# A change to a kernel

A Trainium2 kernel in raw Bass. Each change is traced through the code before it is run; then its result is given, and at the end why.

## The inputs

From the reference program:

~~~python
kernel_name = 'mk_decoder_postln_d2_seqx_r4_061b62'
~~~

The reference program's inputs, by name, type and shape:

~~~text
x: float32 [8, 256, 256]
ctx_1024: float32 [8, 256, 256]
L0_attn_norm1_w: float32 [256]
L0_attn_norm1_b: float32 [256]
L0_attn_wq: float32 [256, 256]
L0_attn_bq: float32 [256]
L0_attn_wk: float32 [256, 256]
L0_attn_bk: float32 [256]
L0_attn_wv: float32 [256, 256]
L0_attn_bv: float32 [256]
L0_attn_wg: float32 [256, 256]
L0_attn_bg: float32 [256]
L0_attn_wo: float32 [256, 256]
L0_attn_bo: float32 [256]
L0_attn_gn_w: float32 [256]
L0_attn_gn_b: float32 [256]
L0_attn_norm2_w: float32 [256]
L0_attn_norm2_b: float32 [256]
L0_attn_w_in: float32 [256, 1364]
L0_attn_b_in: float32 [1364]
L0_attn_w_out: float32 [682, 256]
L0_attn_b_out: float32 [256]
L0_xattn_w_q: float32 [256, 256]
L0_xattn_b_q: float32 [256]
L0_xattn_w_k: float32 [256, 256]
L0_xattn_b_k: float32 [256]
L0_xattn_w_v: float32 [256, 256]
L0_xattn_b_v: float32 [256]
L0_xattn_w_o: float32 [256, 256]
L0_xattn_b_o: float32 [256]
L0_ffn_W_r: float32 [256, 256]
L0_ffn_W_k: float32 [256, 256]
L0_ffn_W_v: float32 [256, 256]
L0_ffn_mu_r: float32 [256]
L0_ffn_mu_k: float32 [256]
L1_attn_W_qkv: float32 [256, 768]
L1_attn_b_qkv: float32 [768]
L1_attn_W_out: float32 [256, 256]
L1_attn_b_out: float32 [256]
L1_attn_rel_emb_k: float32 [129, 16]
L1_attn_rel_emb_v: float32 [129, 16]
L1_xattn_igate_w: float32 [4, 768]
L1_xattn_igate_b: float32 [4]
L1_xattn_fgate_w: float32 [4, 768]
L1_xattn_fgate_b: float32 [4]
L1_xattn_out_w: float32 [256]
L1_ffn_w_q: float32 [256, 2048]
L1_ffn_bn_gamma: float32 [2048]
L1_ffn_bn_beta: float32 [2048]
L1_ffn_keys: float32 [8, 64, 2, 128]
L1_ffn_down_embed: float32 [4096, 256]
L1_ffn_up_embed: float32 [4096, 256]
~~~

## The kernel

This version passes the check below. Parts that the changes do not touch are left out, as marked.

~~~python
import math
from contextlib import ExitStack
import concourse.bass as bass
from concourse import mybir
import numpy as np
P = 128
BATCHES = 8
SEQ = 256
D = 256
DC = D // P
TT = SEQ // P
HEADS = 16
HD = D // HEADS
GROUPS = 4
# ... lines 15 to 63 left out
def turn(pe, dst, src, ident):
    for t in range(TT):
        for c in range(DC):
            last = pe.transpose(dst[:, c, t * P:t * P + P], src[:, t, c * P:c * P + P], ident[:])
    return last
def project(pe, dst, wt, src):
    for c in range(DC):
        last = pe.matmul(dst, wt[:, c], src[:, c, :], start=c == 0, stop=c == DC - 1)
    return last
def by_token(pe, dst, src, wt):
    for t in range(TT):
        for c in range(DC):
            last = pe.matmul(dst[:, t, :], src[:, c, t * P:t * P + P], wt[:, c, :],
# ... lines 77 to 93 left out
def retention_layer(nc, mem, bank, ident, room, ident_in, x_in, x_out, w, nb):
# ... lines 95 to 101 left out
    XS = 4
    UNITS = GROUPS * nb
# ... lines 104 to 149 left out
    STEPS = range(-3, UNITS + 10)
    def unit(k):
        return k if 0 <= k < UNITS else None
# ... lines 153 to 573 left out
    def scores_read(engine):
        engine.wait_ge(s_mm, 4 * UNITS)
    def far_taken(engine):
        engine.wait_ge(far_ready, 4 * UNITS)
    def sums_taken(engine):
        engine.wait_ge(rU_ready, UNITS)
# ... lines 580 to 587 left out
def cross_attention_layer(nc, mem, bank, ident, room, before, x_out, w, nb):
# ... lines 589 to 594 left out
    XS = 5
    RING = 6
    UNITS = GROUPS * nb
# ... lines 598 to 604 left out
    xin, cT, xT = sb("xin", [XS, TT, D]), sb("cT", [2, DC, SEQ]), room(12288, 2, DC, SEQ)
# ... lines 606 to 629 left out
    STEPS = range(-4, UNITS + 10)
    def unit(k):
        return k if 0 <= k < UNITS else None
# ... lines 633 to 707 left out
    def scalar(act):
# ... lines 709 to 717 left out
        for s in STEPS:
# ... lines 719 to 724 left out
            if (b := x_turn_of(s)) is not None:
# ... lines 726 to 728 left out
                nc.scalar.activation(xT[:, b % 2], tiles(work), ACT.Copy).then_inc(xT_ready, 1)
# ... lines 730 to 805 left out
    def tensor(pe):
# ... lines 807 to 828 left out
        def second(U):
            b = U // GROUPS
            pe.wait_ge(nmx_placed[b % 2], GROUPS * 16 * (b // 2 + 1))
            for t in range(TT):
                for r in range(4):
# ... lines 834 to 836 left out
                    if t == 0 and r >= 2:
                        pe.wait_ge(max_taken, min(4 * (U + 5) + r - 1, 4 * UNITS))
# ... lines 839 to 886 left out
        def project_q(b, m):
# ... lines 888 to 890 left out
            for g in range(DC):
                last = project(pe, tiles(work)[:, g], wq[:, :, g * P:g * P + P], xT[:, b % 2])
# ... lines 893 to 949 left out
    def sums_taken(engine):
        engine.wait_ge(oU_ready, UNITS)
    return programs, dict(take_x=take_x, held=XS, give_x=give_x, ring_taken=ring_taken, work_taken=work_taken,
                          sums_taken=sums_taken)
def channel_mix_layer(nc, mem, bank, ident, before, x_out, w, nb):
    XS = 4
    UNITS = GROUPS * nb
# ... lines 957 to 1087 left out
    def tensor(pe):
        yield
        for s in STEPS:
            if (b := batch(s)) is not None:
# ... lines 1092 to 1094 left out
                if b == 0:
                    before["ring_taken"](pe, UNITS)
# ... lines 1097 to 1106 left out
            if (b := batch(s + 2)) is not None:
                pe.wait_ge(x_loaded[b % XS], 16 * (b // XS + 1))
                if b < 2:
                    before["ring_taken"](pe, UNITS - 1)
# ... lines 1111 to 1122 left out
def relative_attention_layer(nc, mem, bank, ident, room, yout, ident_in, x_in, x_out, w, nb):
# ... lines 1124 to 1134 left out
    UNITS = GROUPS * nb
# ... lines 1136 to 1144 left out
    XS = 6
    xin, xT = sb("xin", [XS, TT, D]), sb("xT", [2, DC, SEQ])
# ... lines 1147 to 1175 left out
    STEPS = range(-5, UNITS + 7)
    def unit(k):
        return k if 0 <= k < UNITS else None
# ... lines 1179 to 1276 left out
    def scalar(act, beside):
# ... lines 1278 to 1294 left out
        for s in STEPS:
            if (b := x_turn_of(s - 1)) is not None:
# ... lines 1297 to 1299 left out
                nc.scalar.activation(xT[:, b % 2], tiles(bank[0]), ACT.Copy).then_inc(xT_ready, 1)
# ... lines 1301 to 1439 left out
    def tensor(pe, beside):
# ... lines 1441 to 1449 left out
        def scores(U, s):
# ... lines 1451 to 1465 left out
            last_table = min(U + 1, UNITS - 1)
# ... lines 1467 to 1540 left out
        def all_read(s):
            if (n := min(s + 4, UNITS)) >= 1:
                pe.wait_ge(qr_act, 2 * n)
                pe.wait_ge(qr_dve, 2 * n)
            if (n := min(s + 2, UNITS)) >= 1:
                pe.wait_ge(summed_ready, 4 * n)
        for s in STEPS:
# ... lines 1548 to 1574 left out
            if (b := project_of(s)) is not None:
# ... lines 1576 to 1579 left out
                for k, wt, done in ((0, wq, q_mm), (1, wk, k_mm)):
                    for g in range(DC):
                        last = project(pe, tiles(bank[k])[:, g], wt[:, :, g * P:g * P + P], xT[:, b % 2])
# ... lines 1583 to 1585 left out
                by_token(pe, tiles(bank[2]), xT[:, b % 2], wv).then_inc(v_mm, 1)
# ... lines 1587 to 1604 left out
    def table_saved(engine):
        for k in range(2):
            engine.wait_ge(qr_saved[k], 16 * (UNITS // 2))
    def bias_read(engine):
        engine.wait_ge(summed_ready, 4 * UNITS)
    def probs_taken(engine, k):
        engine.wait_ge((pT_act, pT_dve)[k], 2 * UNITS)
    def dist_taken(engine):
        engine.wait_ge(wT_act, UNITS)
    def turned_read(engine):
        engine.wait_ge(values_mm, UNITS)
# ... lines 1616 to 1618 left out
def mlstm_layer(nc, front, bank, ident, room, before, later, x_out, w, nb):
    NH, DH = 4, 64
    HP = NH // 2
    R = NH * nb
    HW = DH + 1
    UNITS = HP * nb
# ... lines 1625 to 1643 left out
    xT = room(8192, nb, DC, SEQ)
# ... lines 1645 to 1675 left out
    percol_mm, percol_ready, d_mm, decay_ready = (sem("percol_mm"), sem("percol_ready"), sem("d_mm"),
                                                  sem("decay_ready"))
# ... lines 1678 to 1684 left out
    STEPS = range(-1, UNITS + 6)
    def unit(k):
        return k if 0 <= k < UNITS else None
# ... lines 1688 to 1701 left out
    def d_bank(U, k):
        return bank[HP * (U % 2) + k]
# ... lines 1704 to 1810 left out
    def scalar(act, beside):
        yield
        def keep_x(b):
            act.wait_ge(turned, b + 1)
            nc.scalar.activation(xT[:, b], tiles(turn_bank(b)), ACT.Copy).then_inc(xT_act, 1)
# ... lines 1816 to 1841 left out
        for s in STEPS:
            if (U := unit(s + 1)) is not None:
# ... lines 1844 to 1847 left out
                for k in range(HP):
                    row = NH * b + HP * pair + k
                    for t, cut in enumerate((slice(0, 256), slice(256, SPAN))):
                        last = nc.scalar.activation(decay[:, U % 2, k, cut], d_bank(U, k)[:, cut], ACT.Exp,
                                                    bias=percol[:, 0, t, row:row + 1])
                last.then_inc(decay_ready, 1)
# ... lines 1854 to 1866 left out
    def vector(dve, beside):
        dve.wait_ge(gates_loaded, 16 * len(gate_loads))
        def keep_x(b):
            dve.wait_ge(turned, b + 1)
            dve.tensor_copy(xT[:, b], tiles(turn_bank(b))).then_inc(xT_dve, 1)
# ... lines 1872 to 1908 left out
        for s in STEPS:
            if (U := unit(s)) is not None:
                dve.wait_ge(decay_ready, U + 1)
# ... lines 1912 to 1959 left out
    def tensor(pe, beside):
# ... lines 1961 to 1965 left out
                else:
                    pe.wait_ge(x_loaded[0], 16 * (nb - 3))
                x = xin[:, b]
            else:
                x = before["result"](pe, b)
            if b < 2:
                before["probs_taken"](pe, b)
            else:
                pe.wait_ge((xT_act, xT_dve)[b % 2], b // 2)
            turn(pe, tiles(turn_bank(b)), x, ident).then_inc(turned, 1)
        def add_lines(wide, b, src, first, last):
            at = GW * (b % 4)
            for k in range(DC):
                done = pe.matmul(bank[6][at:at + GW, SEQ:2 * SEQ], wide[:, k, b // 4], src[:, k],
                                 start=first and k == 0, stop=last and k == DC - 1)
            return done
        def lines_of_context(b):
            if b == 0:
                pe.wait_ge(consts, 1)
                before["dist_taken"](pe)
                pe.wait_ge(c_loaded, 16 * nb)
            add_lines(w_c, b, cT[:, b], b < 4, False)
        def lines_of_x(b):
            pe.wait_ge((xT_act, xT_dve)[b % 2], b // 2 + 1)
            done = add_lines(w_x, b, xT[:, b], False, b >= 4)
            if b == nb - 1:
                done.then_inc(lines_mm, 1)
        for k in range(FRONT):
            for b in ((0, 1), (2,), (3,), (4, 5), (), (), ())[k]:
                turn_x(b)
            for b in ((), (), (), (0, 1, 2), (3, 4, 5), (6, 7), ())[k]:
                lines_of_context(b)
            if k == 5:
                turn_x(nb - 2)
            for b in ((), (), (), (), (), (0, 1, 2, 3, 4, 5), (6,))[k]:
                lines_of_x(b)
            yield
        turn_x(nb - 1)
        lines_of_x(nb - 1)
        pe.wait_ge(gates_loaded, 16 * len(gate_loads))
        pe.wait_ge(lines_ready, 1)
        pe.matmul(bank[6][:, 0:SEQ], select[:], lines[:], start=True, stop=True).then_inc(gates_mm, 1)
        def products(U):
            b, pair = U // HP, U % HP
            if U >= 1:
                pe.wait_ge(c_ready, U)
            for t in range(TT):
                for k in range(HP):
                    at = slice(k * DH, k * DH + DH)
                    last = pe.matmul(qk_bank(k)[:, 256 * t:256 * t + 256 - P * t],
                                     cT[at, b, pair, t * P:t * P + P], xT[at, b, pair, t * P:SEQ],
                                     start=True, stop=True)
            last.then_inc(qk_mm, 1)
        def distances(U):
            b, pair = U // HP, U % HP
            if U >= 2:
                pe.wait_ge(decay_ready, U - 1)
            for k in range(HP):
                pe.matmul(d_bank(U, k)[:, 0:SPAN], minus[:, NH * b + HP * pair + k], m_parts[:],
                          start=True, stop=False)
                behind = d_bank(U, k)[:].rearrange("p (t s) -> p t s", t=TT)[:, :, 0:P]
                last = pe.matmul(behind, ident16[:], mask16[:], start=False, stop=True)
            last.then_inc(d_mm, 1)
        def outputs(U):
            b, pair = U // HP, U % HP
            pe.wait_ge(c_ready, U + 1)
            if U == 0:
                pe.wait_ge(v_loaded, 16 * TT * nb)
                pe.wait_ge(v_ones, 1)
                pe.wait_ge(percol_ready, 1)
            if b >= 1:
                pe.wait_ge(hn_part, b)
            for k in range(HP):
                h = HP * pair + k
                pe.matmul(h_bank(0)[:, h], c[:, U % 2, k, 0:P], v[:, b, 0, h], start=True, stop=True)
                pe.matmul(h_bank(1)[:, h], c[:, U % 2, k, P:256], v[:, b, 0, h], start=True, stop=False)
                last = pe.matmul(h_bank(1)[:, h], c[:, U % 2, k, 256:SPAN], v[:, b, 1, h], start=False, stop=True)
            last.then_inc(h_mm, 1)
        def columns(kind, row):
            for t in range(TT):
# ... lines 2046 to 2051 stand in the diff
        products(0)
        keep_going(4)
        pe.wait_ge(a_ready, 1)
        columns(0, a)
        keep_going(2)
        pe.wait_ge(exact_ready, 1)
        pe.wait_ge(m_ready, 1)
        for s in STEPS:
            if (U := unit(s)) is not None and U >= 1:
                products(U)
            if (U := unit(s + 1)) is not None:
                if U == 9:
                    later["centre_taken"](pe)
                distances(U)
# ... lines 2066 to 2072 stand in the diff
        sp.wait_ge(stored[b % 2], 16 * (b // 2 + 1))
        sp.dma_start(to, batch_of(x_out, b)).then_inc(done, 16)
    def result(engine, b):
        engine.wait_ge(y_ready, b + 1)
        return yout[:, b % 2]
    def finished(engine):
        for k in range(2):
            engine.wait_ge(stored[k], 16 * (nb // 2))
    def decays_made(engine, units=UNITS):
        engine.wait_ge(decay_ready, units)
    def outputs_read(engine):
        engine.wait_ge(hn_part, nb)
    yield dict(sync=sync, gpsimd=gpsimd, scalar=scalar, vector=vector, tensor=tensor), dict(
        give_x=give_x, result=result, finished=finished, decays_made=decays_made, outputs_read=outputs_read)
def later_layers(nc, mem, bank, ident_in, x_in, x_mids, x_out, w_first, w_second, w_third, nb):
    ident = mem.enter_context(nc.sbuf_tensor("later_ident", [P, P], F32))
    FRONT_STEP = GROUPS * nb
    openings = dict(sync=(FRONT_STEP - 14, *range(FRONT_STEP - 11, FRONT_STEP - 11 + nb), FRONT_STEP - 2,
                          FRONT_STEP - 1), gpsimd=range(FRONT_STEP - 13, FRONT_STEP - 12 + nb),
                    scalar=(FRONT_STEP - 1,), vector=(FRONT_STEP - 1,), tensor=(FRONT_STEP - 1,))
    of_rel, of_mls, of_peer = {}, {}, {}
    with ExitStack() as middle:
        shared = middle.enter_context(nc.sbuf_tensor("later_shared", [P, 13312], F32))
        yout = middle.enter_context(nc.sbuf_tensor("rel_yout", [P, 2, TT, D], F32))
        def room(at, *shape):
            return shaped(shared[:, at:at + math.prod(shape)], shape)
        parts = mlstm_layer(nc, middle, bank, ident, room, of_rel, of_peer, x_mids[1], w_second, nb)
        next(parts)
        with ExitStack() as early:
            first, waits = relative_attention_layer(nc, early, bank, ident, room, yout, ident_in, x_in, x_mids[0],
                                                    w_first, nb)
        of_rel.update(waits)
        second, waits = next(parts)
        of_mls.update(waits)
        parts = peer_layer(nc, mem, bank, ident, of_mls, x_mids[1], x_out, w_third, nb)
        next(parts)
    third, waits = next(parts)
    of_peer.update(waits)
    def chained(name, engine):
        last = third[name](engine)
        def beside_mls(s):
            next(last)
        steps = second[name](engine, beside_mls)
        def beside(s):
            if s in openings[name] or s >= FRONT_STEP:
                next(steps)
        first[name](engine, beside)
        for _ in steps:
            pass
        for _ in last:
            pass
    with nc.Block() as block:
        @block.sync
        def _(sp):
            chained("sync", sp)
        @block.gpsimd
        def _(pool):
            chained("gpsimd", pool)
        @block.scalar
        def _(act):
            chained("scalar", act)
        @block.vector
        def _(dve):
            chained("vector", dve)
        @block.tensor
        def _(pe):
            chained("tensor", pe)
def peer_layer(nc, mem, bank, ident, before, x_in, x_out, w, nb):
    PH, NK, TOP = 8, 64, 8
    BLOCKS = 2 * PH
    COLS = 32
    TOKENS = nb * SEQ
    CH = 32
    PICKS = PH * TOP
    XW = D + 1
    XS = 3
    SLOTS = 16
    TILES = TT * nb
    LEAD = 12
    NSLOT = 2
# ... lines 2153 to 2170 left out
    xT, xcT = sb("xT", [2, DC, SEQ]), sb("xcT", [DC, SEQ])
# ... lines 2172 to 2298 left out
    def scalar(act):
        def keep_turned(m):
# ... lines 2301 to 2307 left out
            nc.scalar.activation(xT[:, m % 2], tiles(bank[2]), ACT.Copy).then_inc(xT_ready, 1)
# ... lines 2309 to 2504 left out
    def tensor(pe):
# ... lines 2506 to 2573 left out
        def go_down(d):
# ... lines 2575 to 2583 left out
            for e in range(2):
                last = project(pe, tiles(bank[3 + k % 2])[:, e], down[:, :, 2 * k + e, :], xT[:, m % 2])
# ... lines 2586 to 2680 left out
    both = np.stack([padded(w_in[:, :HID], HC * P), padded(w_in[:, HID:], HC * P)], 1)
# ... lines 2682 to 2774 left out
    ident = mem.enter_context(nc.sbuf_tensor("first_ident", [P, P], F32))
# ... lines 2776 to 2820 left out
        bank = [banks.enter_context(nc.psum_tensor(f"bank{k}", [P, 512], F32)) for k in range(8)]
# ... lines 2822 to 2851 left out
~~~

## The check

Each version is built for the chip and then run in the instruction-level simulator with its race detector on. The run must end, and the outputs must be finite and agree with the reference within bounds. A version can fail by a data race, a semaphore race, a deadlock, NaN or inf, wrong values, a read of memory that it has not written, or a refusal by the build. The simulator fills memory that was never written with NaN and refuses most reads of bytes that still belong to an earlier tile. The race detector takes semaphore waits and drains, with what follows from them, as order. Queue order serves between TensorE's matmuls and transposes, except in the row-tile case below; on another engine it does not order a compute instruction's write after an earlier compute instruction's read, whatever the distance. It also counts as data races, when nothing orders them, two engines on one PSUM bank and 32-partition quadrant, reads included; two matmuls from different row tiles of one tiling mode into one bank and quadrant; and two Pool instructions in which different Q7 cores both read or both write the same 16 partitions, the cores being counted from each operand's start partition. A wait on an engine's compute instruction covers its earlier compute instructions. Most reads of SBUF or PSUM bytes last written under another tensor's name are refused, padding included.

## Change 1, to the kernel above

~~~diff
--- before.py
+++ after.py
@@ -2046,6 +2046,9 @@
                 at = (kind * TT + t) * R
                 last = pe.transpose(bank[6][:, at:at + R], row[0:R, t * P:t * P + P], ident[0:R, 0:R])
             last.then_inc(percol_mm, 1)
+        def keep_more(s):
+            pe.wait_ge(decay_ready, s + 1)
+            pe.matmul(d_bank(s, 0)[:], ident[:], xT[:, 0].rearrange("p c s -> p (c s)"), start=True, stop=True)
         def keep_going(n):
             for _ in range(n):
                 pe.matmul(d_bank(1, 0)[:], ident[:], xT[:, 0].rearrange("p c s -> p (c s)"), start=True, stop=True)
@@ -2066,7 +2069,10 @@
             if s == 0:
                 pe.wait_ge(floor_ready, 1)
                 columns(1, floor_row)
+                keep_going(4)
             if (U := unit(s - 1)) is not None:
+                if 2 <= s < UNITS:
+                    keep_more(s)
                 outputs(U)
             beside(s)
     def give_x(sp, b, to, done):
~~~

### Trace

1. The diff, in order.
 - Hunk 1 adds `keep_more(s)`: a wait `decay_ready >= s + 1`, then one 512-column matmul from `ident` and `xT[:, 0]` into `d_bank(s, 0)`.
 - Hunk 2a adds `keep_going(4)` at `s == 0`, after `columns(1, floor_row)`. It makes four matmuls into `d_bank(1, 0)`, with no wait and no increment.
 - Hunk 2b calls `keep_more(s)` for `2 <= s < UNITS`, before `outputs(s - 1)`.
 - No semaphore increment is added.

2. Constants. `HP = 4 // 2 = 2`, and `nb` is 8 if all batches are passed, so `UNITS = 16`. `d_bank(U, k)` is `bank[HP * (U % 2) + k]`: even units use banks 0 and 1, odd units banks 2 and 3. `d_bank(s, 0)` is therefore bank 0 or bank 2.

3. Operand legality. The moving operand is `xT[:, 0]`, DC*SEQ = 2*256 = 512 fp32 columns, and the output is one whole 2 KiB bank. `ident` is 128 by 128. The older `keep_going` has the same shapes, which fit the one-bank limit. `xT[:, 0]` is written by ACT's `keep_x(0)`, and PE waited for it in `lines_of_x(0)` through `xT_act >= 1`. Written, and under the same name.

4. `keep_more`, first trip, s = 2. Earlier on PE, step 1 ran `distances(2)` into banks 0 and 1. Step 2 runs `products(2)`, then `distances(3)` into banks 2 and 3 after `decay_ready >= 2`. The new wait is `decay_ready >= 3`. ACT puts one increment on the last activation of each unit, so 3 means unit 2's reads of bank 0 are complete. The matmul then overwrites spent scores. Next, `distances(4)` at s = 3 waits `decay_ready >= 3` and begins with `start=True`, so nothing of the filler survives.

5. Middle trip, s = 7: bank 2, wait 8, unit 7 read. Last trip, s = 15: bank 2, wait 16, which equals the total of 16 increments. Can the wait deadlock? Unit s's decay needs `d_mm` from `distances(s)`, issued at step s - 1. Any reuse of its `decay` slot would need `c` of unit s - 2, whose products are already issued. No printed line makes a cycle.

6. Could `keep_more` hit a bank lent to the later layer? `later["centre_taken"](pe)` stands before `distances(9)`, so a lent bank 2 or 3 around steps 6 to 8 is conceivable. The peer lines that choose the bank and step are left out; this stays open and carries little weight.

7. Now `keep_going(4)` at s = 0. PE order from the printed lines: the old calls `keep_going(4)` and `keep_going(2)` precede the loop. At s = -1, `distances(0)` fills banks 0 and 1. At s = 0, `unit(s + 1)` is 1, so `distances(1)` fills banks 2 and 3 without a wait (`if U >= 2` is false) and raises `d_mm` to 2. Only then come `floor_ready`, `columns(1, floor_row)` and the new calls. Their target `d_bank(1, 0)` is bank 2, holding unit 1's unread distances.

8. Who reads bank 2? ACT at its own s = 0 runs `nc.scalar.activation(decay[:, U % 2, k, cut], d_bank(U, k)[:, cut], ACT.Exp, ...)` with U = 1, then makes `decay_ready` 2. Does PE wait for that before the filler? The loop's first wait on `decay_ready` is `U - 1` = 1 in `distances(2)`, at s = 1, and `decay_ready >= 2` comes only in `distances(3)`. Both are later.

9. Could `floor_ready >= 1` carry the order? Only if its producer follows unit 1's decay. That increment is in lines left out. The floor row goes with the row statistics awaited at `m_ready`, and nothing printed ties it to unit 1's exponentials. On the printed lines, PE writes bank 2 while ACT may be reading it in all four quadrants. The Trainium skill's PSUM page counts TensorE writing and ScalarE reading one bank and quadrant at once as a collision, and asks for a semaphore guard by bank.

10. The values would also suffer: `start=True` overwrites the distances with turned x, so exponentials of unit 1 could be wrong or large. The unordered access precedes any output comparison.

11. Weighing. `keep_more` is guarded by the exact count. The unguarded filler over `distances(1)` is the leading fault, softened only by the unseen place of `floor_ready`. The forecast is a data race on bank 2 between PE's filler and ACT's read for unit 1.

Verdict before the run: it fails with a data race (chance of passing: 27 in 100).

### Result

The version failed with a data race.

~~~text
PsumBankConflict: PSUM bank conflict (core 0): Activation READ(bank2) and the earlier PE WRITE(bank2) both use PSUM bank 2, partitions 0-31, and nothing orders them: the earlier instruction is PE instruction #4431 and engine Activation is only synchronized with PE instructions through #4425.
Prior Instruction I-17145 :  PE Matmult out=[dt.float32@bank2_set:[[512, 128], [1, 512]]] in=[dt.float32@later_shared_set+8192:[[13312, 128], [1, 512]], dt.float32@later_ident_set:[[128, 128], [1, 128]]] start_tensor_calc=True stop_tensor_calc=True tile_size=(128, 128) tile_position=(0, 0) 
Current Instruction I-9051 : ACT Activation wait:S[mls_d_mm]>=2 out=[dt.float32@mls_decay_set+768:[[1536, 128], [1, 256]]] in=[dt.float32@bank2_set:[[512, 128], [1, 256]], dt.float32@mls_percol_set+2:[[128, 128], [1, 1]], 1, 0] func=ActivationFunctionType.Exp 
~~~

## Trying a fix

Steps 7 and 8 found it: PE #4431 is filler into `bank2` from `keep_going(4)`, and I-9051 reads unit 1's scores under `mls_d_mm >= 2`, which orders PE only through #4425. Unit 0's spent bank 0, guarded by `decay_ready >= 1`, keeps four fillers there without waiting for unit 1.

~~~diff
--- before.py
+++ after.py
@@ -2070,5 +2070,6 @@
                 pe.wait_ge(floor_ready, 1)
                 columns(1, floor_row)
-                keep_going(4)
+                for _ in range(4):
+                    keep_more(0)
             if (U := unit(s - 1)) is not None:
                 if 2 <= s < UNITS:
~~~

Each filler now waits for unit 0's last exponential and writes bank 0, which `distances(2)` takes under the same count and begins with `start=True`. ACT makes that increment at its step -1, so a deadlock is unlikely. The first fault may have hidden another: `keep_more(7)` writes bank 2 at step 7, perhaps while the later layer holds it before `centre_taken` at `distances(9)`. That left-out use is the main risk. Chance of passing: 66 in 100.

The patched version passed the check.

The run confirms that four `keep_more(0)` calls on bank 0 remove the race, and it met neither the feared deadlock nor a conflict at `keep_more(7)`; the patched version was not run on a chip. The patch cures the fault. The late fillers stay, but they give up their freedom to run before unit 0's exponentials end. Only the first of their four equal waits can hold PE. The doubt about `keep_more(7)` was a guess at left-out lines.

## Why change 1 failed

The rule is that of the Trainium skill's PSUM page: two engines on one bank and quadrant need a semaphore between them. Before the change, the two older `keep_going` calls wrote bank 2 ahead of `distances(1)`, whose `start=True` matmul replaced their data in the columns below `SPAN`, the only ones that ACT reads, and `distances(3)` waited for `decay_ready >= 2`. A chip would be harmed too: the accesses can collide, and a filler landing first replaces the distances (not run).

The trace in hindsight. Steps 7 and 8 decided it, and both hold. Step 4 is false where it says that nothing of the filler survives: the filler writes 512 columns, while `distances` writes only columns 0 to `SPAN`. The message's row of 1536 elements for `decay`, which holds 2 units of 2 lines, makes `SPAN` 384. Columns 384 to 511 keep filler, which is harmless because ACT's cuts end at `SPAN`. Step 9 left open whether `floor_ready` carried the order, its producer being left out; the message settles that it did not. Step 6 rested on left-out lines of the later layer; the patched version keeps `keep_more` unchanged, so in the simulator that doubt closes, as does step 5's deadlock question. Step 10's wrong values were not observed, since the run stopped at the race.

To carry over. When filler matmuls are added to keep TensorE busy, find what the target PSUM bank holds at that point in PE's order: a call harmless before the real product is issued can destroy it, or collide with its reader, from the product's issue until the reader's completion, unless a wait puts the call after that reader.
